# DLRM tower: lookups and Gram steps share one five-bank PSUM tensor, with longer id and row rings and a reordered first chunk

A Trainium2 kernel in raw Bass, reviewed for correctness before it was run.

## The reference

~~~python
import numpy as np
import jax
import jax.numpy as jnp
def _softmax(x, axis=-1):
    return jax.nn.softmax(x, axis=axis)
def _gelu(x):
    return jax.nn.gelu(x, approximate=True)
def _silu(x):
    return jax.nn.silu(x)
def _sigmoid(x):
    return jax.nn.sigmoid(x)
def _layernorm(x, axis=-1, eps=1e-05):
    m = jnp.mean(x, axis=axis, keepdims=True)
    v = jnp.var(x, axis=axis, keepdims=True)
    return (x - m) / jnp.sqrt(v + eps)
def _scatter_add(tgt, idx, src, axis=0):
    return tgt.at[idx].add(src)
def _segment_sum(src, seg, n):
    return jax.ops.segment_sum(src, seg, n)
kernel_name = 'mk_dlrm_tower_d1_rec_r8_a581c6'
def setup_inputs(seed: int=0):
    np.random.seed(seed)
    _w = jnp.asarray
    def _rec_inputs():
        import jax
        import jax.numpy as jnp
        _tk = jax.random.key(seed)
        ids = jnp.stack([jax.random.randint(jax.random.fold_in(_tk, 200 + f), (2048,), 0, v, jnp.int32) for f, v in enumerate([1250, 125000, 12500, 1250, 1000, 1250, 1250, 12500, 1250, 1000, 1250, 1000, 1000, 12500, 1000, 1250, 1250, 12500, 12500, 1250, 1000, 1000, 1250, 12500, 12500, 1000])], axis=1)
        tbl_0 = 0.05 * jax.random.normal(jax.random.fold_in(_tk, 500 + 0), (1250, 128), jnp.float32)
        tbl_1 = 0.05 * jax.random.normal(jax.random.fold_in(_tk, 500 + 1), (125000, 128), jnp.float32)
        tbl_2 = 0.05 * jax.random.normal(jax.random.fold_in(_tk, 500 + 2), (12500, 128), jnp.float32)
        tbl_3 = 0.05 * jax.random.normal(jax.random.fold_in(_tk, 500 + 3), (1250, 128), jnp.float32)
        tbl_4 = 0.05 * jax.random.normal(jax.random.fold_in(_tk, 500 + 4), (1000, 128), jnp.float32)
        tbl_5 = 0.05 * jax.random.normal(jax.random.fold_in(_tk, 500 + 5), (1250, 128), jnp.float32)
        tbl_6 = 0.05 * jax.random.normal(jax.random.fold_in(_tk, 500 + 6), (1250, 128), jnp.float32)
        tbl_7 = 0.05 * jax.random.normal(jax.random.fold_in(_tk, 500 + 7), (12500, 128), jnp.float32)
        tbl_8 = 0.05 * jax.random.normal(jax.random.fold_in(_tk, 500 + 8), (1250, 128), jnp.float32)
        tbl_9 = 0.05 * jax.random.normal(jax.random.fold_in(_tk, 500 + 9), (1000, 128), jnp.float32)
        tbl_10 = 0.05 * jax.random.normal(jax.random.fold_in(_tk, 500 + 10), (1250, 128), jnp.float32)
        tbl_11 = 0.05 * jax.random.normal(jax.random.fold_in(_tk, 500 + 11), (1000, 128), jnp.float32)
        tbl_12 = 0.05 * jax.random.normal(jax.random.fold_in(_tk, 500 + 12), (1000, 128), jnp.float32)
        tbl_13 = 0.05 * jax.random.normal(jax.random.fold_in(_tk, 500 + 13), (12500, 128), jnp.float32)
        tbl_14 = 0.05 * jax.random.normal(jax.random.fold_in(_tk, 500 + 14), (1000, 128), jnp.float32)
        tbl_15 = 0.05 * jax.random.normal(jax.random.fold_in(_tk, 500 + 15), (1250, 128), jnp.float32)
        tbl_16 = 0.05 * jax.random.normal(jax.random.fold_in(_tk, 500 + 16), (1250, 128), jnp.float32)
        tbl_17 = 0.05 * jax.random.normal(jax.random.fold_in(_tk, 500 + 17), (12500, 128), jnp.float32)
        tbl_18 = 0.05 * jax.random.normal(jax.random.fold_in(_tk, 500 + 18), (12500, 128), jnp.float32)
        tbl_19 = 0.05 * jax.random.normal(jax.random.fold_in(_tk, 500 + 19), (1250, 128), jnp.float32)
        tbl_20 = 0.05 * jax.random.normal(jax.random.fold_in(_tk, 500 + 20), (1000, 128), jnp.float32)
        tbl_21 = 0.05 * jax.random.normal(jax.random.fold_in(_tk, 500 + 21), (1000, 128), jnp.float32)
        tbl_22 = 0.05 * jax.random.normal(jax.random.fold_in(_tk, 500 + 22), (1250, 128), jnp.float32)
        tbl_23 = 0.05 * jax.random.normal(jax.random.fold_in(_tk, 500 + 23), (12500, 128), jnp.float32)
        tbl_24 = 0.05 * jax.random.normal(jax.random.fold_in(_tk, 500 + 24), (12500, 128), jnp.float32)
        tbl_25 = 0.05 * jax.random.normal(jax.random.fold_in(_tk, 500 + 25), (1000, 128), jnp.float32)
        _rk = jax.random.fold_in(_tk, 7)
        r_dense_features = -0.000520686 + 1.00062 * jax.random.normal(jax.random.fold_in(_rk, 101), (2048, 128), jnp.float32)
        W_top1 = 0.0405887 * jax.random.normal(jax.random.fold_in(_tk, 801), (607, 512), jnp.float32)
        W_top2 = 0.0441942 * jax.random.normal(jax.random.fold_in(_tk, 802), (512, 256), jnp.float32)
        W_top3 = 0.0625 * jax.random.normal(jax.random.fold_in(_tk, 803), (256, 1), jnp.float32)
        b_top1 = jnp.zeros((512,), jnp.float32)
        b_top2 = jnp.zeros((256,), jnp.float32)
        return (r_dense_features, ids, tbl_0, tbl_1, tbl_2, tbl_3, tbl_4, tbl_5, tbl_6, tbl_7, tbl_8, tbl_9, tbl_10, tbl_11, tbl_12, tbl_13, tbl_14, tbl_15, tbl_16, tbl_17, tbl_18, tbl_19, tbl_20, tbl_21, tbl_22, tbl_23, tbl_24, tbl_25, W_top1, b_top1, W_top2, b_top2, W_top3)
    r_dense_features, ids, tbl_0, tbl_1, tbl_2, tbl_3, tbl_4, tbl_5, tbl_6, tbl_7, tbl_8, tbl_9, tbl_10, tbl_11, tbl_12, tbl_13, tbl_14, tbl_15, tbl_16, tbl_17, tbl_18, tbl_19, tbl_20, tbl_21, tbl_22, tbl_23, tbl_24, tbl_25, W_top1, b_top1, W_top2, b_top2, W_top3 = _rec_inputs()
    def _L0_rec_setup():
        import jax, jax.numpy as jnp
        import numpy as np
        F = 26
        N = F + 1
        _TRIU_I, _TRIU_J = np.triu_indices(N, k=1)
        key = jax.random.key(seed)
        k1, k2 = jax.random.split(key)
        B, D = (2048, 128)
        dense_features = jax.random.normal(k1, (B, D), dtype=jnp.float32)
        sparse_features = jax.random.normal(k2, (B, F, D), dtype=jnp.float32)
        return {'dense_features': dense_features, 'sparse_features': sparse_features}
    _L0_rec_all = _L0_rec_setup()
    _L0_rec_in = {k: v for k, v in _L0_rec_all.items() if k in ()}
    del _L0_rec_all
    return {'r_dense_features': r_dense_features, 'ids': ids, 'tbl_0': tbl_0, 'tbl_1': tbl_1, 'tbl_2': tbl_2, 'tbl_3': tbl_3, 'tbl_4': tbl_4, 'tbl_5': tbl_5, 'tbl_6': tbl_6, 'tbl_7': tbl_7, 'tbl_8': tbl_8, 'tbl_9': tbl_9, 'tbl_10': tbl_10, 'tbl_11': tbl_11, 'tbl_12': tbl_12, 'tbl_13': tbl_13, 'tbl_14': tbl_14, 'tbl_15': tbl_15, 'tbl_16': tbl_16, 'tbl_17': tbl_17, 'tbl_18': tbl_18, 'tbl_19': tbl_19, 'tbl_20': tbl_20, 'tbl_21': tbl_21, 'tbl_22': tbl_22, 'tbl_23': tbl_23, 'tbl_24': tbl_24, 'tbl_25': tbl_25, 'W_top1': W_top1, 'b_top1': b_top1, 'W_top2': W_top2, 'b_top2': b_top2, 'W_top3': W_top3}
def reference(r_dense_features, ids, tbl_0, tbl_1, tbl_2, tbl_3, tbl_4, tbl_5, tbl_6, tbl_7, tbl_8, tbl_9, tbl_10, tbl_11, tbl_12, tbl_13, tbl_14, tbl_15, tbl_16, tbl_17, tbl_18, tbl_19, tbl_20, tbl_21, tbl_22, tbl_23, tbl_24, tbl_25, W_top1, b_top1, W_top2, b_top2, W_top3):
    import jax
    import jax.numpy as jnp
    def _L0_rec_ref(dense_features, sparse_features):
        import jax, jax.numpy as jnp
        import numpy as np
        F = 26
        N = F + 1
        _TRIU_I, _TRIU_J = np.triu_indices(N, k=1)
        combined = jnp.concatenate([dense_features[:, None, :], sparse_features], axis=1)
        interactions = jnp.einsum('bnd,bmd->bnm', combined, combined)
        interactions_flat = interactions[:, _TRIU_I, _TRIU_J]
        return jnp.concatenate([dense_features, interactions_flat], axis=1)
    e = jnp.stack([tbl_0[ids[:, 0]], tbl_1[ids[:, 1]], tbl_2[ids[:, 2]], tbl_3[ids[:, 3]], tbl_4[ids[:, 4]], tbl_5[ids[:, 5]], tbl_6[ids[:, 6]], tbl_7[ids[:, 7]], tbl_8[ids[:, 8]], tbl_9[ids[:, 9]], tbl_10[ids[:, 10]], tbl_11[ids[:, 11]], tbl_12[ids[:, 12]], tbl_13[ids[:, 13]], tbl_14[ids[:, 14]], tbl_15[ids[:, 15]], tbl_16[ids[:, 16]], tbl_17[ids[:, 17]], tbl_18[ids[:, 18]], tbl_19[ids[:, 19]], tbl_20[ids[:, 20]], tbl_21[ids[:, 21]], tbl_22[ids[:, 22]], tbl_23[ids[:, 23]], tbl_24[ids[:, 24]], tbl_25[ids[:, 25]]], axis=1)
    z = _L0_rec_ref(r_dense_features, e)
    z = z.reshape(z.shape[0], -1)
    h = jnp.concatenate([z, r_dense_features], axis=1)
    h = jnp.maximum(h @ W_top1 + b_top1, 0.0)
    h = jnp.maximum(h @ W_top2 + b_top2, 0.0)
    y = h @ W_top3
    return y
_drawn_inputs = setup_inputs
def setup_inputs(seed=0):
    import zlib
    import numpy as np
    out = dict(_drawn_inputs(seed))
    spreads = {'b_top1': (0.0, 0.1), 'b_top2': (0.0, 0.1)}
    factors = {}
    for name, (base, spread) in spreads.items():
        noise = np.random.default_rng([zlib.crc32(name.encode()), seed]).standard_normal(out[name].shape)
        drawn = base * np.exp(spread * noise) if base else spread * noise
        out[name] = jnp.asarray(drawn.astype(out[name].dtype))
    for name, factor in factors.items():
        out[name] = (out[name] * factor).astype(out[name].dtype)
    return out
~~~

## The kernel before

This version passed the check below.

~~~python
from contextlib import ExitStack
import concourse.bass as bass
from concourse import mybir
BATCH, DIM = 2048, 128
ROWS = (1250, 125000, 12500, 1250, 1000, 1250, 1250, 12500, 1250, 1000, 1250, 1000, 1000, 12500, 1000, 1250,
        1250, 12500, 12500, 1250, 1000, 1000, 1250, 12500, 12500, 1000)
FIELDS = len(ROWS)
SHORT, LONG = 1000, 1250
LONGS = [f for f in range(FIELDS) if ROWS[f] == LONG][:2]
ONE_HOT = [f for f in range(FIELDS) if ROWS[f] == SHORT] + LONGS
GATHERED = [f for f in range(FIELDS) if f not in ONE_HOT]
PART_ROWS = 125
EVEN_ROWS = PART_ROWS // 16 * 16
VECTORS = FIELDS + 1
DENSE = VECTORS - 1
PAIRS = VECTORS * (VECTORS - 1) // 2
DELTAS = VECTORS // 2
TILE = 128
TILES = 2
CHUNK = TILES * TILE
CHUNKS = BATCH // CHUNK
ALL_TILES = CHUNKS * TILES
BANK = 512
QUADS = 4
COUPLE = 2
PRODUCT = COUPLE * VECTORS
HALF_ARRAY = 64
PRODUCT_ROWS = HALF_ARRAY + PRODUCT
CHUNK_GROUPS = CHUNK // QUADS
STEP_GROUPS = 8
STEP_BANKS = 3
TILE_STEPS = TILE // QUADS // STEP_GROUPS
CHUNK_STEPS = TILES * TILE_STEPS
BATCH_VECTORS = BANK // TILE
TILE_ROWS = len(GATHERED)
TILE_BATCHES = -(-TILE_ROWS // BATCH_VECTORS)
CHUNK_BATCHES = TILES * TILE_BATCHES
RING = 28
TILE_SLOTS = 3
PAIR = BANK // CHUNK
HOT = len(ONE_HOT)
HOT_PAIRS = HOT // PAIR
PARTS = [ROWS[ONE_HOT[PAIR * j]] // PART_ROWS for j in range(HOT_PAIRS)]
FIRST_PART = [PAIR * sum(PARTS[:j]) for j in range(HOT_PAIRS + 1)]
FIRST_MASK = [sum(PARTS[:j]) for j in range(HOT_PAIRS + 1)]
MASKS = FIRST_MASK[-1]
MASK_RING = 8
ID_RING = 3
KINDS = [ROWS[SHORT_] // PART_ROWS for SHORT_ in (ONE_HOT[0], ONE_HOT[-1])]
HIDDEN1, HIDDEN2 = 512, 256
PAIR_TILES = 3
PAIR_ROWS = PAIRS // PAIR_TILES
KTILES = PAIR_TILES + 1
MTILES1, MTILES2 = HIDDEN1 // 128, HIDDEN2 // 128
WRAP = VECTORS + DELTAS - 1
SLOT = QUADS * CHUNK_GROUPS
SLOTS = VECTORS * WRAP + (VECTORS + 1) * (VECTORS - 1) + 1
FIRST_SLOT = VECTORS * (WRAP - DELTAS)
SCRATCH_DMAS = 2 * QUADS
def tile_batch(b):
    return range(b * BATCH_VECTORS, min((b + 1) * BATCH_VECTORS, TILE_ROWS))
def batch_of_row(g):
    return g // TILE_ROWS * TILE_BATCHES + g % TILE_ROWS // BATCH_VECTORS
def part_of(h, k):
    j, m = divmod(h, PAIR)
    return FIRST_PART[j] + m * PARTS[j] + k
def build(nc, dense, ids, ids_of_field, tables, w1, b1, w2, b2, w3, out):
    fp32, fp32r, int32 = mybir.dt.float32, mybir.dt.float32r, mybir.dt.int32
    ALU, ACT = mybir.AluOpType, mybir.ActivationFunctionType
    scratch = [nc.dram_tensor(f"scratch{n}", (SLOTS, QUADS, CHUNK_GROUPS), fp32, kind="Internal").ap()
               for n in range(2)]
    with ExitStack() as ctx:
        def sb(name, shape, dt=fp32):
            return ctx.enter_context(nc.sbuf_tensor(name, shape, dt))
        def ps(name, shape):
            return ctx.enter_context(nc.psum_tensor(name, shape, fp32))
        def sem(name):
            return ctx.enter_context(nc.semaphore(name))
        identity = sb("identity", [128, 128])
        row_of_int = sb("row_of_int", [128, len(KINDS)], int32)
        row_of = sb("row_of", [128, len(KINDS)])
        ids_sb = sb("ids_sb", [TILE, ALL_TILES, FIELDS], int32)
        hot_ids = sb("hot_ids", [128, ID_RING, PAIR * CHUNK], int32)
        masks = sb("masks", [PART_ROWS, MASK_RING, PAIR * CHUNK], fp32r)
        high = sb("high", [PART_ROWS, FIRST_PART[-1], DIM], fp32r)
        low = sb("low", [PART_ROWS, FIRST_PART[-1], DIM], fp32r)
        rows = sb("rows", [TILE, RING, DIM])
        vectors = sb("vectors", [DIM, TILE_SLOTS * TILE, VECTORS])
        products = sb("products", [128, PRODUCT, CHUNK_GROUPS])
        dense_sb = sb("dense_sb", [DIM, 2, CHUNK])
        features = sb("features", [128, KTILES, CHUNK])
        w1_sb = sb("w1_sb", [128, KTILES, HIDDEN1])
        w2_sb = sb("w2_sb", [128, MTILES1, HIDDEN2])
        w3_sb = sb("w3_sb", [128, MTILES2])
        b1_sb = sb("b1_sb", [128, MTILES1])
        b2_sb = sb("b2_sb", [128, MTILES2])
        hidden1 = sb("hidden1", [128, MTILES1, CHUNK])
        hidden2 = sb("hidden2", [128, MTILES2, CHUNK])
        y_sb = hidden2[0:1, 1, :]
        w1_again = hidden2[:, :, :].rearrange("p m n -> p (m n)")
        spare = ((vectors[:, 2 * TILE:3 * TILE, :].rearrange("p s v -> p (s v)"), (0, 1, 8)),
                 (products[:, :, :].rearrange("p x g -> p (x g)"), (2, 3, 9)),
                 (w1_sb[:, :, :].rearrange("p k n -> p (k n)"), (4, 5)),
                 (features[:, :, :].rearrange("p k n -> p (k n)"), (6,)),
                 (hidden1[:, :, :].rearrange("p k n -> p (k n)"), (7,)))
        def stage(h):
            for place, hs in spare:
                if h in hs:
                    at = sum(PARTS[before // PAIR] for before in hs[:hs.index(h)]) * DIM
                    return place[:, at:at + PARTS[h // PAIR] * DIM].rearrange("p (k d) -> p k d", d=DIM)
        moved = ps("moved", [128, BANK])
        gram = ps("gram", [128, STEP_BANKS, BANK])
        found = ps("found", [128, 2, PAIR, CHUNK])
        mlp = ps("mlp", [128, 2, BANK])
        ids_loaded = [sem(f"ids_loaded{n}") for n in range(2)]
        hot_ids_loaded = [sem(f"hot_ids_loaded{n}") for n in range(ID_RING)]
        dense_loaded = [sem(f"dense_loaded{n}") for n in range(2)]
        table_loaded = [sem(f"table_loaded{n}") for n in range(HOT)]
        weights_loaded = sem("weights_loaded")
        constants_made = sem("constants_made")
        rows_loaded = [sem(f"rows_loaded{b}") for b in range(CHUNK_BATCHES)]
        rows_numbered = sem("rows_numbered")
        gram_cleared = sem("gram_cleared")
        high_made = sem("high_made")
        low_made = sem("low_made")
        weights_summed = sem("weights_summed")
        mask_made = sem("mask_made")
        mask_used = sem("mask_used")
        pair_kept = sem("pair_kept")
        dense_placed = sem("dense_placed")
        dense_kept = sem("dense_kept")
        batch_ready = sem("batch_ready")
        batch_kept = sem("batch_kept")
        step_ready = sem("step_ready")
        step_kept = sem("step_kept")
        scratch_written = sem("scratch_written")
        pairs_loaded = sem("pairs_loaded")
        first_ready = sem("first_ready")
        first_kept = sem("first_kept")
        second_ready = sem("second_ready")
        second_kept = sem("second_kept")
        y_ready = sem("y_ready")
        y_kept = sem("y_kept")
        out_written = sem("out_written")
        WEIGHTS = 7
        CONSTANTS = 4
        def of_tile(t):
            return t % TILE_SLOTS * TILE
        def of_chunk(c, v, count):
            first, second = of_tile(TILES * c), of_tile(TILES * c + 1)
            whole = vectors[:, first:first + 1, v:v + 1]
            return bass.AP(whole.tensor, whole.offset,
                           [list(whole.ap[0]), [1, count], [(second - first) * VECTORS, TILES], [VECTORS, TILE]])
        block = ctx.enter_context(nc.Block())
        @block.sync
        def _(sp):
            def load_ids(n, tiles):
                sp.dma_start(ids_sb[:, tiles, :],
                             ids[tiles.start * TILE:tiles.stop * TILE, :].rearrange("(t p) f -> p t f", p=TILE))\
                    .then_inc(ids_loaded[n], 16)
            def load_table(h):
                table, parts = tables[ONE_HOT[h]], PARTS[h // PAIR]
                for p in (slice(0, EVEN_ROWS), slice(EVEN_ROWS, PART_ROWS)):
                    sp.dma_start(stage(h)[p, :, :],
                                 table[p.start * parts:p.stop * parts, :].rearrange("(p k) d -> p k d", k=parts))\
                        .then_inc(table_loaded[h], 16)
            def load_hot_ids(c, j):
                n = c * HOT_PAIRS + j
                if c >= CHUNKS:
                    return
                if n >= ID_RING:
                    c_, j_ = divmod(n - ID_RING, HOT_PAIRS)
                    sp.wait_ge(mask_made, c_ * MASKS + FIRST_MASK[j_ + 1])
                sp.dma_start(hot_ids[:, n % ID_RING, :],
                             ids_of_field[c:c + 1, j * PAIR * CHUNK:(j + 1) * PAIR * CHUNK]
                             .broadcast_to([128, PAIR * CHUNK])).then_inc(hot_ids_loaded[n % ID_RING], 16)
            def load_dense(c):
                if c >= CHUNKS:
                    return
                if c >= 2:
                    sp.wait_ge(dense_kept, c - 1)
                sp.dma_start(dense_sb[:, c % 2, :], dense[c * DIM:(c + 1) * DIM, :]).then_inc(dense_loaded[c % 2], 16)
            def write_products(c):
                sp.wait_ge(step_kept, (c + 1) * CHUNK_STEPS)
                if c >= 2:
                    sp.wait_ge(pairs_loaded, 16 * (c - 1))
                for q in range(QUADS):
                    couple, s = divmod(q, COUPLE)
                    block_row, block_column = HALF_ARRAY * couple + VECTORS * s, VECTORS * (COUPLE - 1 - s)
                    for rows_, columns, slot in (
                        ((0, VECTORS - 1), (0, VECTORS - 1), VECTORS * (WRAP - VECTORS + 1)),
                        ((DELTAS + 1, VECTORS), (VECTORS - DELTAS, VECTORS), (VECTORS + 1) * (DELTAS + 1)),
                    ):
                        height, width = rows_[1] - rows_[0], columns[1] - columns[0]
                        into = bass.AP(scratch[c % 2].tensor, slot * SLOT + q * CHUNK_GROUPS,
                                       [[(VECTORS + 1) * SLOT, height], [VECTORS * SLOT, width], [1, CHUNK_GROUPS]])
                        sp.dma_start(into, products[block_row + rows_[0]:block_row + rows_[1],
                                                    block_column + columns[0]:block_column + columns[1], :])\
                            .then_inc(scratch_written, 16)
            def load_pairs(c):
                sp.wait_ge(scratch_written, 16 * SCRATCH_DMAS * (c + 1))
                if c:
                    sp.wait_ge(first_ready, MTILES1 * c)
                sp.dma_start(features[0:PAIR_ROWS, 0:PAIR_TILES, :],
                             scratch[c % 2][FIRST_SLOT:FIRST_SLOT + PAIRS, :, :]
                             .rearrange("(k p) q g -> p k (q g)", p=PAIR_ROWS)).then_inc(pairs_loaded, 16)
            def store_y(c):
                if c < 0:
                    return
                sp.wait_ge(y_kept, c + 1)
                sp.dma_start(out[c * CHUNK:(c + 1) * CHUNK, :].rearrange("b o -> o b"), y_sb).then_inc(out_written, 16)
            load_ids(0, slice(0, TILES))
            load_hot_ids(0, 0)
            load_table(0)
            load_table(1)
            load_ids(1, slice(TILES, ALL_TILES))
            load_hot_ids(0, 1)
            load_table(2)
            load_table(3)
            load_hot_ids(0, 2)
            load_table(4)
            load_table(5)
            load_dense(0)
            for h in range(6, HOT):
                load_table(h)
            load_hot_ids(0, 3)
            load_hot_ids(0, 4)
            sp.wait_ge(low_made, HOT)
            for into, source in (
                (w1_sb[0:PAIR_ROWS, 0:PAIR_TILES, :], w1[0:PAIRS, :].rearrange("(k p) n -> p k n", p=PAIR_ROWS)),
                (w1_sb[:, PAIR_TILES, :], w1[PAIRS:PAIRS + DIM, :]),
                (w1_again, w1[PAIRS + DIM:PAIRS + 2 * DIM, :]),
                (w2_sb[:, :, :], w2.rearrange("(k p) n -> p k n", p=128)),
                (w3_sb[:, :], w3),
                (b1_sb[:, :], b1),
                (b2_sb[:, :], b2),
            ):
                sp.dma_start(into, source).then_inc(weights_loaded, 16)
            load_dense(1)
            load_hot_ids(1, 0)
            load_hot_ids(1, 1)
            load_hot_ids(1, 2)
            def chunk(i):
                write_products(i - 1)
                load_hot_ids(i, 3)
                load_hot_ids(i, 4)
                load_pairs(i - 1)
                load_hot_ids(i + 1, 0)
                load_hot_ids(i + 1, 1)
                load_dense(i + 1)
                load_hot_ids(i + 1, 2)
                store_y(i - 2)
            for i in range(1, CHUNKS):
                chunk(i)
            write_products(CHUNKS - 1)
            load_pairs(CHUNKS - 1)
            store_y(CHUNKS - 2)
            store_y(CHUNKS - 1)
            sp.wait_ge(out_written, 16 * CHUNKS)
        @block.gpsimd
        def _(pool):
            nc.gpsimd.memset(identity[:, :], 0.0).then_inc(constants_made, 1)
            for n, parts in enumerate(KINDS):
                nc.gpsimd.iota(row_of_int[:, n:n + 1], pattern=[[1, 1]], base=0, channel_multiplier=parts)\
                    .then_inc(constants_made, 1)
            pool.wait_ge(constants_made, CONSTANTS - 1)
            nc.gpsimd.affine_select(out=identity[:, :], in_=identity[:, :], compare_op=ALU.not_equal, fill=1.0,
                                    base=0, pattern=[[-1, 128]], channel_multiplier=1).then_inc(constants_made, 1)
            def gather(tile, b):
                last = tile * TILE_ROWS + tile_batch(b)[-1]
                if last >= RING:
                    pool.wait_ge(batch_ready, batch_of_row(last - RING) + 1)
                for v in tile_batch(b):
                    f = GATHERED[v]
                    pool.indirect_dma_start(
                        rows[:, (tile * TILE_ROWS + v) % RING, :], None, tables[f][:, :],
                        bass.IndirectOffsetOnAxis(ap=ids_sb[:, tile, f:f + 1], axis=0),
                    ).then_inc(rows_loaded[tile % TILES * TILE_BATCHES + b], 16)
            for tile in range(ALL_TILES):
                if tile == 0:
                    pool.wait_ge(ids_loaded[0], 16)
                if tile == TILES:
                    pool.wait_ge(ids_loaded[1], 16)
                for b in range(TILE_BATCHES):
                    gather(tile, b)
        @block.tensor
        def _(pe):
            def turn(t, b):
                if t >= ALL_TILES:
                    return
                n = t * TILE_BATCHES + b
                batch = tile_batch(b)
                pe.wait_ge(rows_loaded[t % TILES * TILE_BATCHES + b], (t // TILES + 1) * 16 * len(batch))
                if n:
                    pe.wait_ge(batch_kept, n)
                for m, v in enumerate(batch):
                    last = nc.tensor.transpose(moved[:, m * TILE:(m + 1) * TILE],
                                               rows[:, (t * TILE_ROWS + v) % RING, :], identity[:, :])
                last.then_inc(batch_ready, 1)
            def look_up(c, j):
                n = c * HOT_PAIRS + j
                if n >= 2:
                    pe.wait_ge(pair_kept, n - 1)
                if c == 0:
                    pe.wait_ge(low_made, PAIR * (j + 1))
                for k in range(PARTS[j]):
                    mask = c * MASKS + FIRST_MASK[j] + k
                    pe.wait_ge(mask_made, mask + 1)
                    for m in range(PAIR):
                        for part in (high, low):
                            last = nc.tensor.matmul(found[:, n % 2, m, :], part[:, part_of(j * PAIR + m, k), :],
                                                    masks[:, mask % MASK_RING, m * CHUNK:(m + 1) * CHUNK],
                                                    start=(part is high and m == 0 and k == 0),
                                                    stop=(part is low and m == PAIR - 1 and k == PARTS[j] - 1))
                    last.then_inc(mask_used, 1)
            def multiply(c, s):
                n = c * CHUNK_STEPS + s
                if n == 0:
                    pe.wait_ge(gram_cleared, 1)
                if s == 0:
                    pe.wait_ge(batch_kept, c * CHUNK_BATCHES + TILE_BATCHES)
                    pe.wait_ge(pair_kept, (c + 1) * HOT_PAIRS)
                    pe.wait_ge(dense_placed, c + 1)
                if s == TILE_STEPS:
                    pe.wait_ge(batch_kept, (c + 1) * CHUNK_BATCHES)
                if n >= STEP_BANKS:
                    pe.wait_ge(step_kept, n + 1 - STEP_BANKS)
                t, of_step = divmod(s, TILE_STEPS)
                for g in range(STEP_GROUPS):
                    at = of_tile(c * TILES + t) + (of_step * STEP_GROUPS + g) * QUADS
                    for couple in range(QUADS // COUPLE):
                        two = vectors[:, at + couple * COUPLE:at + (couple + 1) * COUPLE, :]\
                            .rearrange("d s v -> d (s v)")
                        to = couple * HALF_ARRAY
                        last = nc.tensor.matmul(gram[to:to + PRODUCT, n % STEP_BANKS, g * PRODUCT:(g + 1) * PRODUCT],
                                                two, two, start=True, stop=True, tile_position=(0, to))
                last.then_inc(step_ready, 1)
            def first_layer(c, m):
                if c < 0:
                    return
                if m == 0:
                    pe.wait_ge(pairs_loaded, 16 * (c + 1))
                    pe.wait_ge(dense_kept, c + 1)
                    if c == 0:
                        pe.wait_ge(weights_summed, 1)
                    else:
                        pe.wait_ge(second_kept, MTILES2 * c)
                        pe.wait_ge(y_kept, c)
                if m >= 2:
                    pe.wait_ge(first_kept, MTILES1 * c + m - 1)
                for k in range(KTILES):
                    height = PAIR_ROWS if k < PAIR_TILES else DIM
                    last = nc.tensor.matmul(mlp[:, m % 2, 0:CHUNK], w1_sb[0:height, k, m * 128:(m + 1) * 128],
                                            features[0:height, k, :], start=(k == 0), stop=(k == KTILES - 1))
                last.then_inc(first_ready, 1)
            def second_layer(c, m):
                if c < 0:
                    return
                if m == 0:
                    pe.wait_ge(first_kept, MTILES1 * (c + 1))
                for k in range(MTILES1):
                    last = nc.tensor.matmul(mlp[:, m, 0:CHUNK], w2_sb[:, k, m * 128:(m + 1) * 128], hidden1[:, k, :],
                                            start=(k == 0), stop=(k == MTILES1 - 1))
                last.then_inc(second_ready, 1)
            def last_layer(c):
                if c < 0:
                    return
                pe.wait_ge(second_kept, MTILES2 * (c + 1))
                for m in range(MTILES2):
                    last = nc.tensor.matmul(mlp[0:1, 0, 0:CHUNK], w3_sb[:, m:m + 1], hidden2[:, m, :],
                                            start=(m == 0), stop=(m == MTILES2 - 1))
                last.then_inc(y_ready, 1)
            def first_chunk():
                turn(0, 0)
                look_up(0, 0)
                turn(0, 1)
                look_up(0, 1)
                turn(0, 2)
                look_up(0, 2)
                turn(0, 3)
                look_up(0, 3)
                turn(1, 0)
                look_up(0, 4)
                turn(1, 1)
                multiply(0, 0)
                turn(1, 2)
                multiply(0, 1)
                multiply(0, 2)
                turn(1, 3)
                multiply(0, 3)
                multiply(0, 4)
                turn(2, 0)
                multiply(0, 5)
                multiply(0, 6)
                multiply(0, 7)
                turn(2, 1)
            def chunk(i):
                a_now, b_now, a_next = TILES * i, TILES * i + 1, TILES * (i + 1)
                c = i - 1 if i < CHUNKS - 1 else -1
                look_up(i, 0)
                turn(a_now, 2)
                last_layer(i - 2)
                look_up(i, 1)
                turn(a_now, 3)
                look_up(i, 2)
                turn(b_now, 0)
                look_up(i, 3)
                turn(b_now, 1)
                look_up(i, 4)
                first_layer(c, 0)
                multiply(i, 0)
                first_layer(c, 1)
                turn(b_now, 2)
                multiply(i, 1)
                multiply(i, 2)
                first_layer(c, 2)
                turn(b_now, 3)
                multiply(i, 3)
                first_layer(c, 3)
                multiply(i, 4)
                turn(a_next, 0)
                multiply(i, 5)
                second_layer(c, 0)
                multiply(i, 6)
                turn(a_next, 1)
                second_layer(c, 1)
                multiply(i, 7)
            pe.wait_ge(constants_made, CONSTANTS)
            first_chunk()
            for i in range(1, CHUNKS):
                chunk(i)
            for c in (CHUNKS - 2, CHUNKS - 1):
                for m in range(MTILES1):
                    first_layer(c, m)
                for m in range(MTILES2):
                    second_layer(c, m)
                last_layer(c)
        @block.vector
        def _(dve):
            def split(h):
                dve.wait_ge(high_made, h + 1)
                p = slice(part_of(h, 0), part_of(h, PARTS[h // PAIR]))
                nc.vector.tensor_tensor(low[:, p, :], stage(h)[0:PART_ROWS, :, :], high[:, p, :].bitcast(fp32),
                                        ALU.subtract).then_inc(low_made, 1)
            def make_masks(c, j):
                n = c * HOT_PAIRS + j
                dve.wait_ge(hot_ids_loaded[n % ID_RING], 16 * (n // ID_RING + 1))
                for k in range(PARTS[j]):
                    mask = c * MASKS + FIRST_MASK[j] + k
                    if mask >= MASK_RING:
                        dve.wait_ge(mask_used, mask + 1 - MASK_RING)
                    kind = KINDS.index(PARTS[j])
                    nc.vector.tensor_scalar(masks[:, mask % MASK_RING, :], hot_ids[0:PART_ROWS, n % ID_RING, :],
                                            row_of[0:PART_ROWS, kind:kind + 1], float(k),
                                            ALU.subtract, ALU.is_equal).then_inc(mask_made, 1)
            def place_dense(c):
                if c >= 1:
                    dve.wait_ge(step_ready, c * CHUNK_STEPS)
                dve.wait_ge(dense_loaded[c % 2], 16 * (c // 2 + 1))
                nc.vector.tensor_copy(of_chunk(c, DENSE, 1),
                                      dense_sb[:, c % 2, :].rearrange("d (v t s) -> d v t s", v=1, t=TILES))\
                    .then_inc(dense_placed, 1)
            def keep_dense(c):
                if c:
                    dve.wait_ge(first_ready, MTILES1 * c)
                else:
                    dve.wait_ge(low_made, HOT)
                dve.wait_ge(dense_loaded[c % 2], 16 * (c // 2 + 1))
                nc.vector.tensor_copy(features[:, PAIR_TILES, :].rearrange("d (q g) -> d q g", q=QUADS),
                                      dense_sb[:, c % 2, :].rearrange("d (g q) -> d q g", q=QUADS))\
                    .then_inc(dense_kept, 1)
            dve.wait_ge(constants_made, CONSTANTS)
            nc.vector.tensor_copy(row_of[:, :], row_of_int[:, :]).then_inc(rows_numbered, 1)
            nc.vector.memset(gram[0:HALF_ARRAY, :, :], 0.0).then_inc(gram_cleared, 1)
            dve.wait_ge(rows_numbered, 1)
            for j in range(HOT_PAIRS):
                split(PAIR * j)
                split(PAIR * j + 1)
                make_masks(0, j)
            place_dense(0)
            dve.wait_ge(weights_loaded, 16 * WEIGHTS)
            nc.vector.tensor_tensor(w1_sb[:, PAIR_TILES, :], w1_sb[:, PAIR_TILES, :], w1_again[:, :],
                                    ALU.add).then_inc(weights_summed, 1)
            for i in range(1, CHUNKS):
                make_masks(i, 0)
                place_dense(i)
                make_masks(i, 1)
                keep_dense(i - 1)
                for j in range(2, HOT_PAIRS):
                    make_masks(i, j)
            keep_dense(CHUNKS - 1)
        @block.scalar
        def _(act):
            def round_table(h):
                act.wait_ge(table_loaded[h], 32)
                p = slice(part_of(h, 0), part_of(h, PARTS[h // PAIR]))
                nc.scalar.activation(high[:, p, :], stage(h)[0:PART_ROWS, :, :], ACT.Copy).then_inc(high_made, 1)
            def keep_pair(c, j):
                n = c * HOT_PAIRS + j
                if j == 0 and c >= 1:
                    act.wait_ge(step_ready, c * CHUNK_STEPS)
                act.wait_ge(mask_used, c * MASKS + FIRST_MASK[j + 1])
                nc.scalar.activation(of_chunk(c, TILE_ROWS + j * PAIR, PAIR),
                                     found[:, n % 2, :, :].rearrange("d v (t s) -> d v t s", t=TILES), ACT.Copy)\
                    .then_inc(pair_kept, 1)
            def keep_batch(t, b):
                if t >= ALL_TILES:
                    return
                n = t * TILE_BATCHES + b
                batch = tile_batch(b)
                at = of_tile(t)
                if b == 0 and t == TILE_SLOTS - 1:
                    act.wait_ge(low_made, HOT)
                if b == 0 and t >= TILE_SLOTS:
                    act.wait_ge(step_ready, (t - TILE_SLOTS + 1) * TILE_STEPS)
                act.wait_ge(batch_ready, n + 1)
                nc.scalar.activation(
                    vectors[:, at:at + TILE, batch[0]:batch[-1] + 1].rearrange("d s v -> d v s"),
                    moved[:, 0:len(batch) * TILE].rearrange("d (v s) -> d v s", s=TILE), ACT.Copy)\
                    .then_inc(batch_kept, 1)
            def keep_step(c, s):
                n = c * CHUNK_STEPS + s
                first = s * STEP_GROUPS
                if n == 0:
                    act.wait_ge(low_made, HOT)
                if s == 0 and c:
                    act.wait_ge(scratch_written, 16 * SCRATCH_DMAS * c)
                act.wait_ge(step_ready, n + 1)
                nc.scalar.activation(
                    products[0:PRODUCT_ROWS, ::-1, first:first + STEP_GROUPS].rearrange("p x g -> p g x"),
                    gram[0:PRODUCT_ROWS, n % STEP_BANKS, 0:STEP_GROUPS * PRODUCT]
                    .rearrange("p (g x) -> p g x", g=STEP_GROUPS),
                    ACT.Copy).then_inc(step_kept, 1)
            def keep_first(c, m):
                if c < 0:
                    return
                if m == 0 and c:
                    act.wait_ge(second_ready, MTILES2 * c)
                act.wait_ge(first_ready, MTILES1 * c + m + 1)
                nc.scalar.activation(hidden1[:, m, :], mlp[:, m % 2, 0:CHUNK], ACT.Relu, bias=b1_sb[:, m:m + 1])\
                    .then_inc(first_kept, 1)
            def keep_second(c, m):
                if c < 0:
                    return
                if m == 0:
                    if c == 0:
                        act.wait_ge(weights_summed, 1)
                    else:
                        act.wait_ge(out_written, 16 * c)
                act.wait_ge(second_ready, MTILES2 * c + m + 1)
                nc.scalar.activation(hidden2[:, m, :], mlp[:, m, 0:CHUNK], ACT.Relu, bias=b2_sb[:, m:m + 1])\
                    .then_inc(second_kept, 1)
            def keep_y(c):
                if c < 0:
                    return
                act.wait_ge(y_ready, c + 1)
                nc.scalar.activation(
                    y_sb.rearrange("o (g q) -> o q g", q=QUADS),
                    mlp[0:1, 0, 0:CHUNK].rearrange("o (q g) -> o q g", q=QUADS), ACT.Copy).then_inc(y_kept, 1)
            def first_chunk():
                round_table(0)
                keep_batch(0, 0)
                round_table(1)
                round_table(2)
                keep_batch(0, 1)
                round_table(3)
                keep_pair(0, 0)
                round_table(4)
                keep_batch(0, 2)
                round_table(5)
                keep_pair(0, 1)
                round_table(6)
                keep_batch(0, 3)
                round_table(7)
                keep_pair(0, 2)
                round_table(8)
                keep_batch(1, 0)
                round_table(9)
                keep_pair(0, 3)
                keep_batch(1, 1)
                keep_pair(0, 4)
                keep_step(0, 0)
                keep_batch(1, 2)
                keep_step(0, 1)
                keep_step(0, 2)
                keep_batch(1, 3)
                keep_step(0, 3)
                keep_step(0, 4)
                keep_batch(2, 0)
                keep_step(0, 5)
                keep_step(0, 6)
                keep_step(0, 7)
                keep_batch(2, 1)
            def chunk(i):
                a_now, b_now, a_next = TILES * i, TILES * i + 1, TILES * (i + 1)
                c = i - 1 if i < CHUNKS - 1 else -1
                keep_pair(i, 0)
                keep_batch(a_now, 2)
                keep_y(i - 2)
                keep_pair(i, 1)
                keep_batch(a_now, 3)
                keep_pair(i, 2)
                keep_batch(b_now, 0)
                keep_pair(i, 3)
                keep_batch(b_now, 1)
                keep_pair(i, 4)
                keep_first(c, 0)
                keep_step(i, 0)
                keep_first(c, 1)
                keep_batch(b_now, 2)
                keep_step(i, 1)
                keep_step(i, 2)
                keep_first(c, 2)
                keep_batch(b_now, 3)
                keep_step(i, 3)
                keep_first(c, 3)
                keep_step(i, 4)
                keep_batch(a_next, 0)
                keep_step(i, 5)
                keep_second(c, 0)
                keep_step(i, 6)
                keep_batch(a_next, 1)
                keep_second(c, 1)
                keep_step(i, 7)
            first_chunk()
            act.wait_ge(weights_loaded, 16 * WEIGHTS)
            for i in range(1, CHUNKS):
                chunk(i)
            for c in (CHUNKS - 2, CHUNKS - 1):
                for m in range(MTILES1):
                    keep_first(c, m)
                for m in range(MTILES2):
                    keep_second(c, m)
                keep_y(c)
def _w1_order():
    at = {}
    for a in range(VECTORS):
        for b in range(a + 1, VECTORS):
            at[a, b] = DIM + len(at)
    reference = [f + 1 for f in GATHERED + ONE_HOT] + [0]
    order = []
    for delta in range(DELTAS, 0, -1):
        for i in range(VECTORS):
            a, b = reference[i], reference[(i + delta) % VECTORS]
            order.append(at[min(a, b), max(a, b)])
    return order + list(range(DIM)) + list(range(DIM + PAIRS, DIM + PAIRS + DIM))
def kernel(**inputs):
    import numpy as _np
    import concourse.bacc as _bacc
    from concourse import mybir as _mybir
    from concourse.bass_utils import run_bass_kernel_spmd as _run
    nc = _bacc.Bacc("TRN2", target_bir_lowering=False, num_devices=1)
    arrays = {}
    def declare(name, a):
        arrays[f"in_{name}_dram"] = _np.ascontiguousarray(a)
        return nc.dram_tensor(f"in_{name}_dram", a.shape, _mybir.dt.from_np(a.dtype), kind="ExternalInput").ap()
    def chunk_by_chunk(a):
        return a.reshape(CHUNKS, CHUNK, -1).transpose(0, 2, 1)
    dense = declare("dense", chunk_by_chunk(_np.asarray(inputs["r_dense_features"])).reshape(CHUNKS * DIM, CHUNK))
    ids = declare("ids", inputs["ids"])
    ids_of_field = declare("ids_of_field",
                           chunk_by_chunk(_np.asarray(inputs["ids"])[:, ONE_HOT]).reshape(CHUNKS, -1))
    tables = [declare(f"tbl_{f}", inputs[f"tbl_{f}"]) for f in range(FIELDS)]
    w1 = declare("w1", _np.asarray(inputs["W_top1"])[_w1_order()])
    def columns(name):
        return declare(name, _np.asarray(inputs[name]).reshape(-1, 128).T)
    rest = [columns("b_top1"), declare("W_top2", inputs["W_top2"]), columns("b_top2"), columns("W_top3")]
    out = nc.dram_tensor("out_0_dram", (BATCH, 1), _mybir.dt.float32, kind="ExternalOutput").ap()
    build(nc, dense, ids, ids_of_field, tables, w1, *rest, out)
    r = _run(nc, [arrays], core_ids=[0])
    return r.results[0]["out_0_dram"]
~~~

## The change

The two `found` banks and three `gram` banks become one five-bank tensor `banks`. Each one-hot pair owns a bank during a chunk's lookups, and the eight Gram steps then cycle through the same five banks. This removes the per-pair wait in `look_up`, deepens the Gram pipeline from three banks to five, and makes the `gram` memset unnecessary. `ID_RING` grows to 5 and `RING` to 32 so that id and row loads run further ahead. The first chunk starts with masks and lookups, and the next chunk's first masks are paced by `step_ready`.

~~~diff
--- before.py
+++ after.py
@@ -27,16 +27,15 @@
 HALF_ARRAY = 64
 PRODUCT_ROWS = HALF_ARRAY + PRODUCT
 CHUNK_GROUPS = CHUNK // QUADS
 STEP_GROUPS = 8
-STEP_BANKS = 3
 TILE_STEPS = TILE // QUADS // STEP_GROUPS
 CHUNK_STEPS = TILES * TILE_STEPS
 BATCH_VECTORS = BANK // TILE
 TILE_ROWS = len(GATHERED)
 TILE_BATCHES = -(-TILE_ROWS // BATCH_VECTORS)
 CHUNK_BATCHES = TILES * TILE_BATCHES
-RING = 28
+RING = 32
 TILE_SLOTS = 3
 PAIR = BANK // CHUNK
 HOT = len(ONE_HOT)
 HOT_PAIRS = HOT // PAIR
@@ -44,9 +43,10 @@
 FIRST_PART = [PAIR * sum(PARTS[:j]) for j in range(HOT_PAIRS + 1)]
 FIRST_MASK = [sum(PARTS[:j]) for j in range(HOT_PAIRS + 1)]
 MASKS = FIRST_MASK[-1]
 MASK_RING = 8
-ID_RING = 3
+ID_RING = 5
+BANKS = HOT_PAIRS
 KINDS = [ROWS[SHORT_] // PART_ROWS for SHORT_ in (ONE_HOT[0], ONE_HOT[-1])]
 HIDDEN1, HIDDEN2 = 512, 256
 PAIR_TILES = 3
 PAIR_ROWS = PAIRS // PAIR_TILES
@@ -108,10 +108,9 @@
                 if h in hs:
                     at = sum(PARTS[before // PAIR] for before in hs[:hs.index(h)]) * DIM
                     return place[:, at:at + PARTS[h // PAIR] * DIM].rearrange("p (k d) -> p k d", d=DIM)
         moved = ps("moved", [128, BANK])
-        gram = ps("gram", [128, STEP_BANKS, BANK])
-        found = ps("found", [128, 2, PAIR, CHUNK])
+        banks = ps("banks", [128, BANKS, BANK])
         mlp = ps("mlp", [128, 2, BANK])
         ids_loaded = [sem(f"ids_loaded{n}") for n in range(2)]
         hot_ids_loaded = [sem(f"hot_ids_loaded{n}") for n in range(ID_RING)]
         dense_loaded = [sem(f"dense_loaded{n}") for n in range(2)]
@@ -119,9 +118,8 @@
         weights_loaded = sem("weights_loaded")
         constants_made = sem("constants_made")
         rows_loaded = [sem(f"rows_loaded{b}") for b in range(CHUNK_BATCHES)]
         rows_numbered = sem("rows_numbered")
-        gram_cleared = sem("gram_cleared")
         high_made = sem("high_made")
         low_made = sem("low_made")
         weights_summed = sem("weights_summed")
         mask_made = sem("mask_made")
@@ -220,11 +218,13 @@
             load_hot_ids(0, 2)
             load_table(4)
             load_table(5)
             load_dense(0)
-            for h in range(6, HOT):
-                load_table(h)
+            load_table(6)
+            load_table(7)
             load_hot_ids(0, 3)
+            load_table(8)
+            load_table(9)
             load_hot_ids(0, 4)
             sp.wait_ge(low_made, HOT)
             for into, source in (
                 (w1_sb[0:PAIR_ROWS, 0:PAIR_TILES, :], w1[0:PAIRS, :].rearrange("(k p) n -> p k n", p=PAIR_ROWS)),
@@ -236,21 +236,20 @@
                 (b2_sb[:, :], b2),
             ):
                 sp.dma_start(into, source).then_inc(weights_loaded, 16)
             load_dense(1)
-            load_hot_ids(1, 0)
-            load_hot_ids(1, 1)
-            load_hot_ids(1, 2)
+            for j in range(HOT_PAIRS):
+                load_hot_ids(1, j)
             def chunk(i):
                 write_products(i - 1)
-                load_hot_ids(i, 3)
-                load_hot_ids(i, 4)
                 load_pairs(i - 1)
                 load_hot_ids(i + 1, 0)
                 load_hot_ids(i + 1, 1)
                 load_dense(i + 1)
+                store_y(i - 2)
                 load_hot_ids(i + 1, 2)
-                store_y(i - 2)
+                load_hot_ids(i + 1, 3)
+                load_hot_ids(i + 1, 4)
             for i in range(1, CHUNKS):
                 chunk(i)
             write_products(CHUNKS - 1)
             load_pairs(CHUNKS - 1)
@@ -297,43 +296,40 @@
                     last = nc.tensor.transpose(moved[:, m * TILE:(m + 1) * TILE],
                                                rows[:, (t * TILE_ROWS + v) % RING, :], identity[:, :])
                 last.then_inc(batch_ready, 1)
             def look_up(c, j):
-                n = c * HOT_PAIRS + j
-                if n >= 2:
-                    pe.wait_ge(pair_kept, n - 1)
                 if c == 0:
                     pe.wait_ge(low_made, PAIR * (j + 1))
+                else:
+                    pe.wait_ge(step_kept, (c - 1) * CHUNK_STEPS + max(range(j, CHUNK_STEPS, BANKS)) + 1)
                 for k in range(PARTS[j]):
                     mask = c * MASKS + FIRST_MASK[j] + k
                     pe.wait_ge(mask_made, mask + 1)
                     for m in range(PAIR):
                         for part in (high, low):
-                            last = nc.tensor.matmul(found[:, n % 2, m, :], part[:, part_of(j * PAIR + m, k), :],
+                            last = nc.tensor.matmul(banks[:, j, m * CHUNK:(m + 1) * CHUNK], part[:, part_of(j * PAIR + m, k), :],
                                                     masks[:, mask % MASK_RING, m * CHUNK:(m + 1) * CHUNK],
                                                     start=(part is high and m == 0 and k == 0),
                                                     stop=(part is low and m == PAIR - 1 and k == PARTS[j] - 1))
                     last.then_inc(mask_used, 1)
             def multiply(c, s):
                 n = c * CHUNK_STEPS + s
-                if n == 0:
-                    pe.wait_ge(gram_cleared, 1)
                 if s == 0:
                     pe.wait_ge(batch_kept, c * CHUNK_BATCHES + TILE_BATCHES)
                     pe.wait_ge(pair_kept, (c + 1) * HOT_PAIRS)
                     pe.wait_ge(dense_placed, c + 1)
                 if s == TILE_STEPS:
                     pe.wait_ge(batch_kept, (c + 1) * CHUNK_BATCHES)
-                if n >= STEP_BANKS:
-                    pe.wait_ge(step_kept, n + 1 - STEP_BANKS)
+                if s >= BANKS:
+                    pe.wait_ge(step_kept, n + 1 - BANKS)
                 t, of_step = divmod(s, TILE_STEPS)
                 for g in range(STEP_GROUPS):
                     at = of_tile(c * TILES + t) + (of_step * STEP_GROUPS + g) * QUADS
                     for couple in range(QUADS // COUPLE):
                         two = vectors[:, at + couple * COUPLE:at + (couple + 1) * COUPLE, :]\
                             .rearrange("d s v -> d (s v)")
                         to = couple * HALF_ARRAY
-                        last = nc.tensor.matmul(gram[to:to + PRODUCT, n % STEP_BANKS, g * PRODUCT:(g + 1) * PRODUCT],
+                        last = nc.tensor.matmul(banks[to:to + PRODUCT, s % BANKS, g * PRODUCT:(g + 1) * PRODUCT],
                                                 two, two, start=True, stop=True, tile_position=(0, to))
                 last.then_inc(step_ready, 1)
             def first_layer(c, m):
                 if c < 0:
@@ -370,28 +366,28 @@
                     last = nc.tensor.matmul(mlp[0:1, 0, 0:CHUNK], w3_sb[:, m:m + 1], hidden2[:, m, :],
                                             start=(m == 0), stop=(m == MTILES2 - 1))
                 last.then_inc(y_ready, 1)
             def first_chunk():
+                look_up(0, 0)
                 turn(0, 0)
-                look_up(0, 0)
+                look_up(0, 1)
                 turn(0, 1)
-                look_up(0, 1)
+                look_up(0, 2)
                 turn(0, 2)
-                look_up(0, 2)
+                look_up(0, 3)
                 turn(0, 3)
-                look_up(0, 3)
                 turn(1, 0)
                 look_up(0, 4)
                 turn(1, 1)
                 multiply(0, 0)
+                multiply(0, 1)
                 turn(1, 2)
-                multiply(0, 1)
                 multiply(0, 2)
+                multiply(0, 3)
                 turn(1, 3)
-                multiply(0, 3)
                 multiply(0, 4)
+                multiply(0, 5)
                 turn(2, 0)
-                multiply(0, 5)
                 multiply(0, 6)
                 multiply(0, 7)
                 turn(2, 1)
             def chunk(i):
@@ -448,8 +444,10 @@
                 for k in range(PARTS[j]):
                     mask = c * MASKS + FIRST_MASK[j] + k
                     if mask >= MASK_RING:
                         dve.wait_ge(mask_used, mask + 1 - MASK_RING)
+                    if c and j == 0:
+                        dve.wait_ge(step_ready, (c - 1) * CHUNK_STEPS + k + 1)
                     kind = KINDS.index(PARTS[j])
                     nc.vector.tensor_scalar(masks[:, mask % MASK_RING, :], hot_ids[0:PART_ROWS, n % ID_RING, :],
                                             row_of[0:PART_ROWS, kind:kind + 1], float(k),
                                             ALU.subtract, ALU.is_equal).then_inc(mask_made, 1)
@@ -470,11 +468,13 @@
                                       dense_sb[:, c % 2, :].rearrange("d (g q) -> d q g", q=QUADS))\
                     .then_inc(dense_kept, 1)
             dve.wait_ge(constants_made, CONSTANTS)
             nc.vector.tensor_copy(row_of[:, :], row_of_int[:, :]).then_inc(rows_numbered, 1)
-            nc.vector.memset(gram[0:HALF_ARRAY, :, :], 0.0).then_inc(gram_cleared, 1)
             dve.wait_ge(rows_numbered, 1)
-            for j in range(HOT_PAIRS):
+            make_masks(0, 0)
+            split(0)
+            split(1)
+            for j in range(1, HOT_PAIRS):
                 split(PAIR * j)
                 split(PAIR * j + 1)
                 make_masks(0, j)
             place_dense(0)
@@ -495,14 +495,13 @@
                 act.wait_ge(table_loaded[h], 32)
                 p = slice(part_of(h, 0), part_of(h, PARTS[h // PAIR]))
                 nc.scalar.activation(high[:, p, :], stage(h)[0:PART_ROWS, :, :], ACT.Copy).then_inc(high_made, 1)
             def keep_pair(c, j):
-                n = c * HOT_PAIRS + j
                 if j == 0 and c >= 1:
                     act.wait_ge(step_ready, c * CHUNK_STEPS)
                 act.wait_ge(mask_used, c * MASKS + FIRST_MASK[j + 1])
                 nc.scalar.activation(of_chunk(c, TILE_ROWS + j * PAIR, PAIR),
-                                     found[:, n % 2, :, :].rearrange("d v (t s) -> d v t s", t=TILES), ACT.Copy)\
+                                     banks[:, j, :].rearrange("d (v t s) -> d v t s", v=PAIR, t=TILES), ACT.Copy)\
                     .then_inc(pair_kept, 1)
             def keep_batch(t, b):
                 if t >= ALL_TILES:
                     return
@@ -527,9 +526,9 @@
                     act.wait_ge(scratch_written, 16 * SCRATCH_DMAS * c)
                 act.wait_ge(step_ready, n + 1)
                 nc.scalar.activation(
                     products[0:PRODUCT_ROWS, ::-1, first:first + STEP_GROUPS].rearrange("p x g -> p g x"),
-                    gram[0:PRODUCT_ROWS, n % STEP_BANKS, 0:STEP_GROUPS * PRODUCT]
+                    banks[0:PRODUCT_ROWS, s % BANKS, 0:STEP_GROUPS * PRODUCT]
                     .rearrange("p (g x) -> p g x", g=STEP_GROUPS),
                     ACT.Copy).then_inc(step_kept, 1)
             def keep_first(c, m):
                 if c < 0:
@@ -558,37 +557,37 @@
                     y_sb.rearrange("o (g q) -> o q g", q=QUADS),
                     mlp[0:1, 0, 0:CHUNK].rearrange("o (q g) -> o q g", q=QUADS), ACT.Copy).then_inc(y_kept, 1)
             def first_chunk():
                 round_table(0)
-                keep_batch(0, 0)
                 round_table(1)
                 round_table(2)
-                keep_batch(0, 1)
                 round_table(3)
                 keep_pair(0, 0)
+                keep_batch(0, 0)
                 round_table(4)
-                keep_batch(0, 2)
                 round_table(5)
                 keep_pair(0, 1)
+                keep_batch(0, 1)
                 round_table(6)
-                keep_batch(0, 3)
                 round_table(7)
                 keep_pair(0, 2)
+                keep_batch(0, 2)
                 round_table(8)
-                keep_batch(1, 0)
                 round_table(9)
                 keep_pair(0, 3)
+                keep_batch(0, 3)
+                keep_batch(1, 0)
+                keep_pair(0, 4)
                 keep_batch(1, 1)
-                keep_pair(0, 4)
                 keep_step(0, 0)
+                keep_step(0, 1)
                 keep_batch(1, 2)
-                keep_step(0, 1)
                 keep_step(0, 2)
+                keep_step(0, 3)
                 keep_batch(1, 3)
-                keep_step(0, 3)
                 keep_step(0, 4)
+                keep_step(0, 5)
                 keep_batch(2, 0)
-                keep_step(0, 5)
                 keep_step(0, 6)
                 keep_step(0, 7)
                 keep_batch(2, 1)
             def chunk(i):
~~~

## The check

The check is the build for the chip, then a run in the instruction-level simulator with its race detector on. The run must end, and the outputs must be finite and agree with the reference within bounds. The ways it can end:

A. it passes
B. a data race: two accesses to the same memory (SBUF, PSUM or DRAM) that nothing orders, a PSUM bank conflict among them
C. a semaphore race: a wait that different increments can meet, or an increment or clear that is not ordered with a wait and can change what the wait sees
D. deadlock or hang: instructions wait on each other for ever, whether the build finds the cycle, the simulator stops, or the run times out
E. NaN or inf turns up in an output or on the way
F. wrong values: finite, but they differ from the reference by more than the check allows
G. a read of memory that was never written or still holds another tile's data, or an access out of bounds
H. the build refuses the kernel: no space, an operand or instruction that the hardware rules do not allow, or a check of the builder such as low-precision accumulation
I. the chip stops the program with an error

## The review, before the run

**PSUM banks, the riskiest part.** Bank `j` is written by `look_up(c, j)`, read by `keep_pair(c, j)`, then written by `multiply(c, s)` and read by `keep_step(c, s)` for `s % 5 == j`.
- Lookup to read: `act.wait_ge(mask_used, c * MASKS + FIRST_MASK[j + 1])` covers every part of pair `j`.
- Read to Gram write: at `s == 0`, `pe.wait_ge(pair_kept, (c + 1) * HOT_PAIRS)` covers all five banks. PE is in order, so steps 1 to 4 inherit it.
- Steps 5, 6 and 7 reuse banks 0, 1 and 2. `step_kept >= n + 1 - BANKS` is exactly step `s - 5` evacuated.
- Gram to next lookup: `max(range(j, CHUNK_STEPS, BANKS))` gives 5, 6, 7, 3, 4 for `j` = 0 to 4. Each is the last step in that bank, and the `+ 1` makes the count right.

No bank has PE and ACT on it together.

**Removed memset.** `keep_step` reads partitions 0–117, while the Gram matmuls write 0–53 and 64–117. Partitions 54–63 now hold lookup results. Every bank receives all 128 partitions and 512 columns in `look_up` before its first step, so they are written and finite. `write_products` never sends rows 54–63.

**Accumulation bits.** Only the `m == 0`, `k == 0` high matmul has `start`. The Trainium skill's PSUM page says this clears the whole 2 KiB bank on the quadrants written. It writes 128 partitions, so bits left by Gram steps in columns 256–431 are clear when `m == 1` begins. The old `found` reuse relied on the same rule.

**Rings.**
- `hot_ids` slot is now `j`. The reload waits for `mask_made` through masks `(c-1, j)`, and the reader waits for `16 * (c + 1)`. One DMA per semaphore is in flight.
- `rows`: row `last - 32` belongs to batch `(tile-2, b)`. Its `batch_ready` follows PE's wait on the same `rows_loaded` semaphore, so later increments cannot meet the earlier wait. Batches of four align with 32.
- `masks` still waits for `mask_used >= mask - 7`.

**Deadlock, first chunk.**
- Masks 0–7 need no `mask_used`, then `split(0)` and `split(1)` release `look_up(0, 0)`.
- ACT rounds tables 0–3 before `keep_pair(0, 0)`, then 4–5, 6–7 and 8–9. DVE needs 2, 4, 6, 8 and 10 tables before each successive lookup, so ACT always leads.
- `turn(0, 1)` needs `keep_batch(0, 0)`, which needs only `look_up(0, 0)` and `turn(0, 0)`.
- `look_up(0, 4)` follows `turn(1, 0)`, which needs four batches kept; ACT has kept them.
- `multiply(0, 4)` needs eight batches; `keep_batch(1, 3)` comes after steps 2 and 3, already issued.

**Deadlock, later chunks.** The new `dve.wait_ge(step_ready, (c - 1) * CHUNK_STEPS + k + 1)` needs only chunk `c-1` multiplies; `k` ends at 7, so it never exceeds `8c`. Those multiplies need `keep_dense(c-2)`, which DVE ran one trip earlier. `keep_second(i-1, 0)` needs `store_y(i-2)`. SP reaches that after masks `(i, 0)`, `(i, 1)` and `keep_dense(i-1)`, none of which wait on it. The deferred first layer of chunk 6 takes `first_ready` from 24 to 28, as `load_pairs` and `keep_dense` expect.

**Space.** PSUM is 1 + 5 + 2 = 8 banks. SBUF sums to about 211,120 bytes per partition: high and low 86,016, vectors 41,472, masks and rows 16,384 each, products 13,824, hot_ids 10,240, the rest 26,800. The Trainium skill's SBUF page leaves about 208 KiB, or 212,992 bytes, after descriptor scratch. Roughly 1.8 KiB remains for padding and constants. This margin deserves the least trust.

**Safe.**
- No use of `gram`, `found`, `STEP_BANKS` or `gram_cleared` remains.
- The `(v t s)` split of `banks[:, j, :]` matches the old column order.
- `row_of` is still guarded by `rows_numbered` before the first mask.
- Staged tables are still guarded by `low_made`.
- Numerics are unchanged.

Chances: A 88%, B 3%, C 1%, D 2%, E 0.5%, F 1%, G 1%, H 3%, I 0.5%.

Forecast: A

## The result

The version passed the check. It also gave the right result on a Trainium2 chip.

## Why

**Bank reuse.** Bank `j` has four users per chunk: `look_up`, `keep_pair`, `multiply` and `keep_step`.

At `s == 0`, `pe.wait_ge(pair_kept, (c + 1) * HOT_PAIRS)` means all five lookup results have been copied out before any Gram step overwrites them. Steps 1 to 4 follow on the same in-order engine. Steps 5, 6 and 7 wait for `step_kept` of `n + 1 - BANKS`, so steps 0, 1 and 2 have left banks 0, 1 and 2.

The return to lookups is ordered by `max(range(j, CHUNK_STEPS, BANKS)) + 1`. For `j` = 0 to 4 this counts 6, 7, 8, 4 and 5 steps. Waiting for only `j + 1` steps would have let `look_up(c, 0)`, for `c` of 2 or more, overwrite step 5 before ACT read it. There `multiply(c-1, 7)` itself guarantees only that step 2 was kept, and `turn(2 * c, 1)` waits for `keep_batch(2 * c, 0)`, which stands before `keep_step(c-1, 5)` on ACT. For `c` = 1 the first chunk puts `keep_batch(2, 0)` after `keep_step(0, 5)`, so `turn(2, 1)` would have covered step 5. That variant was not run.

**The removed memset.** `keep_step` reads partitions 0–117 and columns 0–431. The Gram matmuls leave partitions 54–63 alone. Those partitions hold lookup results, because `look_up` writes 128 partitions and both 256-column halves of every bank before the first step. The stale values go into `products` rows 54–63, which `write_products` does not send. A bank that no lookup visited would have made this a read of unwritten PSUM. `BANKS = HOT_PAIRS` prevents that.

**Start flag.** One `start` per bank and lookup, on `m == 0`, clears the bits of the whole bank. The second half's first matmul then overwrites the old Gram sums in columns 256–431.

**First-chunk order.** PE now runs `look_up(0, 0)` before `turn(0, 0)`. In code order, ACT runs `round_table(0)` to `round_table(3)`, then `keep_pair(0, 0)`, then `keep_batch(0, 0)`.

Had ACT kept the old order, `keep_batch(0, 0)` would stand before `round_table(1)`. ACT would wait for `turn(0, 0)`, which stands after `look_up(0, 0)` on PE. That lookup waits for `low_made` 2, and `split(1)` on DVE waits for `round_table(1)`, which stands behind ACT's own wait. That is a cycle. It was not run.

**Mask pacing.** `dve.wait_ge(step_ready, (c - 1) * CHUNK_STEPS + k + 1)` names the previous chunk, and with `k` up to 7 it asks for at most `8c`. PE reaches those multiplies without any mask of chunk `c`. With `c` in place of `c - 1`, DVE would wait at the first mask of chunk `c` for `multiply(c, 0)`, which stands after `look_up(c, 0)` on PE, and that lookup needs the mask. It was not run.

**Rings.** `TILE_ROWS` is 16, so with `RING = 32` the gather of `(tile, b)` waits for the transposes of `(tile - 2, b)`. That batch uses the same `rows_loaded` semaphore, and PE has passed its wait on it. At 36 the gather would wait only for the batch before that one, so new increments could meet PE's earlier wait. That was not run.

With `ID_RING = 5`, slot, semaphore and `j` coincide. The reload of a slot waits for `mask_made` over its previous contents.

**Space.** The declared SBUF tensors total 211,120 bytes per partition, 6,144 more than before, and the build accepted them.

**Not settled.** The pass does not show which waits are strictly needed. No run leaves one out, and no timing is shown.

## On a chip

The simulator pass alone leaves open the chip's own `has_written` behaviour, which the Trainium skill's PSUM page describes as one bit per 32-partition quadrant and column, so Gram writes to partitions 32–53 also touch the bits of 54–63. The code is safe under that rule because each lookup's `start` clears all four quadrants of the bank first. The reported Trainium2 run gave the right result; it says nothing about speed.

## The review in hindsight

The forecast was right. The deciding step was the bank count: "gives 5, 6, 7, 3, 4 for `j` = 0 to 4. Each is the last step in that bank, and the `+ 1` makes the count right." It was joined to the `pair_kept` wait at `s == 0`, which closes the other direction of reuse.

The removed memset was also closed from the code: the review compared the partitions `keep_step` reads with those the Gram matmuls write, and found the earlier lookup as the writer of 54–63. The deadlock check followed the new first-chunk order on PE, DVE and ACT and found that "ACT always leads".

The place given least trust, SBUF space, was added up in bytes. The sum is correct and the build accepted it. No real flaw shows.

## What to carry to other kernels

When two PSUM buffers with different periods are merged into one set of banks, list the users of each bank in order and compute, for every bank, which use is the last before the next owner. If an initialising memset is removed, find the instruction that now writes every partition and column the reader covers. When one engine's program order changes, recheck the waits of the engines that feed it. A longer ring must also be counted against the semaphores its transfers share.
